# A change to a kernel

A Trainium2 kernel in raw Bass. Each change is traced through the code before it is run; then its result is given, and at the end why.

## The inputs

From the reference program:

~~~python
kernel_name = 'mk_macaron_d2_jaxref_r8_512e28'
~~~

The reference program's inputs, by name, type and shape:

~~~text
L0_attn_x: float32 [2, 512, 256]
L0_attn_Wq: float32 [256, 256]
L0_attn_bq: float32 [256]
L0_attn_Wk: float32 [64, 256]
L0_attn_bk: float32 [64]
L0_attn_Wv: float32 [64, 256]
L0_attn_bv: float32 [64]
L0_attn_Wo: float32 [256, 256]
L0_attn_bo: float32 [256]
L0_ffn_classifier_w: float32 [12, 256]
L0_ffn_e_score_correction_bias: float32 [12]
L0_ffn_gate_w: float32 [8, 128, 256]
L0_ffn_up_w: float32 [8, 128, 256]
L0_ffn_down_w: float32 [8, 256, 128]
L1_attn_W_qkvz: float32 [256, 12288]
L1_attn_W_ba: float32 [256, 64]
L1_attn_conv_weight: float32 [8192, 1, 4]
L1_attn_A_log: float32 [32]
L1_attn_dt_bias: float32 [32]
L1_attn_norm_weight: float32 [128]
L1_attn_W_out: float32 [4096, 256]
L1_ffn_gate_w: float32 [256, 8]
L1_ffn_gate_b: float32 [8]
L1_ffn_fc1_w: float32 [8, 256, 1024]
L1_ffn_fc1_b: float32 [8, 1024]
L1_ffn_fc2_w: float32 [8, 1024, 256]
L1_ffn_fc2_b: float32 [8, 256]
L1_ffn_alpha: float32 [8]
~~~

## The kernel

This version passes the check below. Parts that the changes do not touch are left out, as marked.

~~~python
from contextlib import ExitStack, contextmanager
import numpy as np
import concourse.bass as bass
from concourse import mybir
ALU = mybir.AluOpType
ACT = mybir.ActivationFunctionType
F32 = mybir.dt.float32
U32 = mybir.dt.uint32
BF16 = mybir.dt.bfloat16
AX_X = mybir.AxisListType.X
P = 128
BANK = 512
B, T, D = 2, 512, 256
# ... lines 14 to 24 left out
HK, HV, DK = 16, 32, 128
GRP = HV // HK
C = 64
NCH = T // C
# ... lines 29 to 131 left out
def moe_zero(nc, m, tag, clsT, bias, gateT, upT, downT, iota_in):
    with ExitStack() as ctx:
# ... lines 134 to 152 left out
        silu = [sb(f"silu{s}", [P, BANK]) for s in range(2)]
# ... lines 154 to 182 left out
        def _(act):
# ... lines 184 to 186 left out
            with act.Fori(0, STEPS) as i:
                for u in range(UNITS):
                    act.wait_ge(gu_ready, i * UNITS + (u + 1))
                    act.wait_ge(h_ready, i * UNITS + (u - 1 + H_FREE))
                    nc.scalar.activation(silu[u % 2][:], gate_b[u % 2], ACT.Silu).then_inc(silu_ready, 1)
# ... lines 192 to 226 left out
        def _(dve):
# ... lines 228 to 250 left out
            def hidden(i, u):
                dve.wait_ge(silu_ready, i * UNITS + (u + 1))
                dve.wait_ge(y_ready, i * 2 * UNITS + (2 * u - 2 + Y_FREE))
                nc.vector.tensor_tensor(h[u % 2][:], silu[u % 2][:], up_b[u % 2], ALU.mult).then_inc(h_ready, 1)
            def accumulate(i, u):
                half = u % 2
                dve.wait_ge(acc_done, i * 2 * UNITS + (2 * u + A_FREE))
                for p in range(2):
                    dve.wait_ge(y_ready, i * 2 * UNITS + (2 * u + p + 1 + Y_FREE))
                    for q in range(2):
                        t = half * HT + 2 * p + q
                        last = nc.vector.scalar_tensor_tensor(
# ... lines 263 to 885 left out
            pe.wait_ge(cum_c, 1)
            cum = cf[:, :, K_CUM, :]
            for n, sel in enumerate((last, last0, last1)):
                pe.matmul(ps[:, 3 + n, 0:HK * NBC], sel[:], cum, start=True, stop=True).then_inc(last_r, 1)
        @block.scalar
        def _(act):
            ln.scalar(act, [ps[:, 4], ps[:, 5]])
            act.wait_ge(az, 1)
            nc.scalar.activation(e[:], z[:], ACT.Abs).then_inc(abs_r, 1)
            act.wait_ge(loaded, 16 * LOADS)
            nc.scalar.activation(neg_a[:], neg_a[:], ACT.Exp).then_inc(expd, 1)
            nc.scalar.activation(braw[:], braw[:], ACT.Exp, scale=-1.0).then_inc(expd, 1)
            act.wait_ge(abs_r, 1)
            nc.scalar.activation(e[:], e[:], ACT.Exp, scale=-1.0).then_inc(expd, 1)
            act.wait_ge(lnd, 1)
            nc.scalar.activation(u[:], u[:], ACT.Ln).then_inc(lnd, 1)
            act.wait_ge(args, 4)
            for k in (K_GE, K_KD, K_GL, K_GL + 1):
                nc.scalar.activation(cf[:, :, k, :], cf[:, :, k, :], ACT.Exp).then_inc(args, 1)
        @block.vector
        def _(dve):
            ln.vector(dve)
            chain = Chain(dve, chain_sem)
            dve.wait_ge(ba_ready, 1)
            dve.wait_ge(loaded, 16 * LOADS)
            for h in range(GRP):
                for j in range(2):
                    src = ps[h * C:(h + 1) * C, j, :].rearrange("p (n k v) -> p k n v", k=HK, v=2 * GRP)
                    rows, cols = slice(h * C, (h + 1) * C), slice(8 * j, 8 * j + 8)
                    chain(nc.vector.tensor_copy(braw[rows, :, cols], src[:, :, :, h]))
                    chain(nc.vector.tensor_tensor(z[rows, :, cols], src[:, :, :, GRP + h],
                                                  dt[rows, :, None].broadcast_to([C, HK, 8]), ALU.add))
            nc.vector.tensor_scalar(t1[:], z[:], 0.0, None, ALU.max).then_inc(az, 1)
            dve.wait_ge(expd, 3)
            chain(nc.vector.tensor_scalar(braw[:], braw[:], 1.0, None, ALU.add))
            chain(nc.vector.reciprocal(cf[:, :, K_BETA, :], braw[:]))
            chain(nc.vector.tensor_scalar(cf[:, :, K_NBETA, :], cf[:, :, K_BETA, :], -1.0, None, ALU.mult))
            chain(nc.vector.tensor_scalar(neg_a[:], neg_a[:], -1.0, None, ALU.mult))
            chain(nc.vector.tensor_scalar(u[:], e[:], 1.0, None, ALU.add))
            nc.vector.tensor_scalar(um1[:], u[:], -1.0, None, ALU.add).then_inc(lnd, 1)
            dve.wait_ge(lnd, 2)
            chain(nc.vector.tensor_scalar(z[:], um1[:], 0.0, None, ALU.is_equal))
            chain(nc.vector.tensor_tensor(z[:], z[:], e[:], ALU.mult))
            chain(nc.vector.tensor_scalar(um1[:], um1[:], 1e-30, None, ALU.max))
            chain(nc.vector.reciprocal(um1[:], um1[:]))
            chain(nc.vector.tensor_tensor(e[:], e[:], um1[:], ALU.mult))
            chain(nc.vector.tensor_tensor(u[:], u[:], e[:], ALU.mult))
            chain(nc.vector.tensor_tensor(u[:], u[:], z[:], ALU.add))
            chain(nc.vector.tensor_tensor(u[:], u[:], t1[:], ALU.add))
            nc.vector.tensor_tensor(g[:], u[:], neg_a[:, :, None].broadcast_to([P, HK, NBC]), ALU.mult).then_inc(g_r, 1)
            dve.wait_ge(cum_r, 1)
            grid = lambda bank: ps[:, bank, 0:HK * NBC].rearrange("p (k n) -> p k n", k=HK)
            nc.vector.tensor_copy(cf[:, :, K_CUM, :], grid(2)).then_inc(cum_c, 1)
            dve.wait_ge(last_r, 3)
            dve.wait_ge(cum_c, 1)
            chain(nc.vector.tensor_tensor(t1[:], grid(3), cf[:, :, K_CUM, :], ALU.subtract))
            clip = lambda out, in_: nc.vector.tensor_scalar(out, in_, -CLIP, CLIP, ALU.max, ALU.min)
            clip(cf[:, :, K_KD, :], t1[:]).then_inc(args, 1)
            clip(cf[:, :, K_GE, :], cf[:, :, K_CUM, :]).then_inc(args, 1)
            clip(cf[:, :, K_GL, :], grid(4)).then_inc(args, 1)
            clip(cf[:, :, K_GL + 1, :], grid(5)).then_inc(args, 1)
            dve.wait_ge(args, 8)
            chain(nc.vector.tensor_scalar(cf[:, :, K_NGE, :], cf[:, :, K_GE, :], -1.0, None, ALU.mult))
TILES_N = 6
W_COL = (1, 0, 2, 3, 4, 5)
CONV_COL = (1, 0, 2, 3)
(C_BETA2, C_NBETA2, C_KNORM, C_QEPS) = range(KINDS, KINDS + 4)
def prepare_order(j):
# ... lines 954 to 960 stand in the diff
    yield ("lower", j, c)
def pair_order(done, build, front, extra=[[]] * 8):
    def both(name, *a):
        return [(name, build[0], build[1] + n, *a) for n in range(2)] if build else []
    def ahead(n, name):
        return [(name, front[0], front[1] + n)] if front else []
    def through(n, name):
        return [(name, done[0], done[1] + n)] if done else []
    yield from through(0, "read_state")
    yield from both("start")
    yield from both("z", 0)
    yield from extra[0]
    yield from through(0, "new_values")
    yield from both("e", 0)
    yield from extra[1]
    yield from both("z", 1)
    yield from through(0, "update")
    yield from both("e", 1)
    yield from extra[2]
    yield from through(1, "read_state")
    yield from both("z", 2)
    yield from ahead(0, "turn")
    yield from through(1, "new_values")
    yield from both("e", 2)
    yield from ahead(0, "gram")
    yield from extra[3]
    yield from through(1, "update")
    yield from ahead(0, "decay")
    yield from both("z", 3)
    yield from ahead(1, "turn")
    yield from extra[4]
    yield from both("e", 3)
    yield from ahead(1, "gram")
    yield from extra[5]
    yield from ahead(1, "decay")
    yield from both("z", 4)
    yield from extra[6]
    yield from both("e", 4)
    yield from ahead(0, "lower")
    yield from extra[7]
def early_order(j):
    return [[("proj", j, 0, "A")], [("proj", j, 1, "C")], [], [("proj", j, 2, "A"), ("tap", j, 0, 0)],
            [("proj", j, 3, "C"), ("tap", j, 0, 1)], [], [], []]
def body_order(last):
    for j in range(2):
        prep = not (last and j == 1)
        early = early_order(j + 2) if not last else [[]] * 8
        q = j + 1
        PR = lambda n, bank: [("proj", q, n, bank)] if prep else []
        TP = lambda u, *ns: [("tap", q, u, n) for n in ns] if prep else []
        SL = lambda *us: [("silu", q, u) for u in us] if prep else []
        NM = lambda *ns: [("norms", q, n) for n in ns] if prep else []
        OUT = lambda name, *ns: [(name, j, n) for n in ns]
        yield from pair_order((j, 0), (j, 2), (j, 4), [
            TP(0, 2), PR(4, "C") + TP(0, 3), [], PR(5, "A") + TP(1, 0), TP(1, 1), PR(6, "A") + SL("k0"),
# ... lines 1016 to 1024 stand in the diff
               + OUT("project_out", 1, 2, 3)]
        yield from pair_order((j, 6), (q, 0) if prep else None, (q, 2) if prep else None,
                              [x + y for x, y in zip(early, out)])
def delta_net(nc, m, tag, W_qkvz, W_ba, conv_w, A_log, dt_bias, norm_w, W_out, table, compact):
    with ExitStack() as ctx:
        coef = ctx.enter_context(nc.sbuf_tensor(f"{tag}_coef", [P, HK, KINDS, NBC], F32))
        delta_gates(nc, m, tag + "g", W_ba, A_log, dt_bias, table, coef)
        sb = lambda name, shape, dt=F32: ctx.enter_context(nc.sbuf_tensor(f"{tag}_{name}", shape, dt))
        sem = ctx.enter_context(semaphores(nc, tag))
        ps = ctx.enter_context(nc.psum_tensor(f"{tag}_ps", [P, 8, BANK], F32))
        w = sb("w", [P, KD, NCOL])
        cw = sb("cw", [P, 4, CONV])
        wout = sb("wout", [P, GRP, D])
        nw = sb("nw", [P, 1])
        raw = sb("raw", [P, 4, B, CONV - 1 + T])
        cv = sb("cv", [P, 4, B, T])
        sq = cv[:, 0:2]
        roots = sb("roots", [P, NBC])
        recips = sb("recips", [P, NBC])
        beta_rk = sb("beta_rk", [P, NBC])
        slots = lambda name, shape: [sb(f"{name}{s}", shape) for s in range(2)]
        cf = slots("cf", [P, KINDS + 4, NBC])
        vv = slots("vv", [P, B, NCH, GRP, C])
        zt = slots("zt", [P, NCH, B, DK])
        qkkq = slots("qkkq", [P, B, NCH, 4, C])
        ones = sb("ones", [P, 1])
        eye2, cap, strict, m1, m1t = (sb(n, [P, C]) for n in ("eye2", "cap", "strict", "m1", "m1t"))
        mz = [sb(f"mz{n}", [P, C]) for n in range(LEVELS)]
        four = lambda name, n=P: [sb(f"{name}{s}", [P, B, n]) for s in range(4)]
        kdk, vt, intra, winv = four("kdk"), four("vt"), four("intra", C), four("winv", C)
        two = lambda name: [sb(f"{name}{s}", [P, B, C]) for s in range(2)]
        x0, ex, ge, bi, w0, zi, nbs = (two(n) for n in ("x0", "ex", "ge", "bi", "w0", "zi", "nbs"))
        ai = sb("ai", [P, 2, B, C])
        wt = [sb(f"wt{s}", [P, 2, B, C]) for s in range(2)]
        wv, vp, qs = (sb(n, [P, B, P]) for n in ("wv", "vp", "qs"))
        state = sb("state", [P, B, GRP, DK])
        kept = sb("kept", [P, B, GRP, DK])
        o = sb("o", [P, NCH, B, DK])
        squared = [sb(f"squared{s}", [P, 2 * B, DK]) for s in range(2)]
        ssq = sb("ssq", [P, NBC])
        rms = sb("rms", [P, NBC])
        oT = m.xn[:].rearrange("p t d -> p (t d)").rearrange("p (h b c n) -> p h b c n", h=GRP, b=B, c=NCH)
        FREE = 8
        pe_sems = "pj ss_r A_r B_r C_r D0_r Z_r E_r PK_r PQ_r V_r SP_r I_r ot_r yp".split()
        act_sems = "ev X_e sl srt A_e E_x AI_r WT_r qs_r vp_r sq_r srt2 oT_r".split()
        dve_sems = "cvd sm_r cf_r B_e X_r C_e T2_r Zi_r w_r S_r of_r ssq_r ms_r on_r y_done chain".split()
        pool_sems = "nb_r EN_r BI_r W0_r kept_r oz_r".split()
        s_ = {n: sem(n) for n in pe_sems + act_sems + dve_sems + pool_sems}
        const_loaded, w_loaded, cw_loaded, wout_loaded, pad = (sem(n) for n in (
            "const_loaded", "w_loaded", "cw_loaded", "wout_loaded", "pad"))
        block = ctx.enter_context(nc.Block())
        bank = [ps[:, n, :] for n in range(8)]
        bA, bB, bC, bF = bank[2], bank[3], bank[4], bank[7]
        bD = [bank[5], bank[6]]
        pairs = lambda t: t.rearrange("p (b n) -> p b n", b=B)
        over_b = lambda t: t[:, None, :].broadcast_to([P, B, C])
        half = lambda h: slice(h * C, (h + 1) * C)
        eye_of = lambda h: m.ident[half(h), half(h)]
        thirds = lambda bank, n: bank[:, n * P:(n + 1) * P].rearrange("p (b n) -> p b n", b=B)
        block_of = lambda bank, n, b, h: bank[half(h), n * P + b * C:n * P + (b + 1) * C]
        CONSTS = 5 + LEVELS + 1
        LOOPS = HK // 2 - 1
        def wait(eng, name, count):
            if not (isinstance(count, int) and count <= 0):
                eng.wait_ge(s_[name], count + FREE)
        def start_counts(eng, names):
            for name in names:
# ... lines 1092 to 1099 left out
                so_far.update(at_first)
            for t in body_order(True):
                step(LOOPS, *t)
        head = lambda i, j: i * 2 + j
        chunk = lambda i, j, c: i * 16 + (8 * j + c)
        pair_count = lambda i, j, c: i * 8 + (4 * j + c // 2)
        stateful = lambda i, j, c: i * 14 + (7 * j + c)
        level = lambda i, j, c, l: i * 80 + ((4 * j + c // 2) * 10 + 2 * l + c % 2)
        cols = lambda f, kind, c: f[:, kind, B * c:B * c + B][:, :, None].broadcast_to([P, B, C])
        col = lambda f, kind, c, b: f[:, kind, B * c + b:B * c + b + 1]
        part = lambda b: slice(b * P, (b + 1) * P)
        at = lambda f, b, c, n: qkkq[f][:, b, c, n:n + 2].rearrange("p k n -> p (k n)")
        q_k, k_k, k_q = (lambda f, b, c, n=n: at(f, b, c, n) for n in range(3))
        added_to_state = ps[:, 0:2, 0:2 * P].rearrange("p h (b n) -> p b h n", b=B)
        whole = lambda t, b, c: t[:, b, c].rearrange("p h n -> p (h n)")
        @block.sync
        def _(sp):
            sp.dma_start(nw[:], norm_w.rearrange("(p a) -> p a", a=1)).then_inc(const_loaded, 16)
            for tile, n in ([(eye2, H_EYE), (cap, H_CAP), (strict, H_STRICT), (m1, H_M1), (m1t, H_M1T)]
                            + [(mz[l], H_MZ + l) for l in range(LEVELS)]):
                sp.dma_start(tile[:], half_const(compact, n)).then_inc(const_loaded, 16)
            def load_in(kh):
                wait(sp, "pj", kh * 12)
                sp.dma_start(w[:], W_qkvz[:, bass.ds(kh * NCOL, NCOL)].rearrange("(k p) n -> p k n", p=P)).then_inc(w_loaded, 16)
                wait(sp, "cvd", kh * 4)
                sp.dma_start(cw[:], conv_w[bass.ds(kh, 1)].rearrange("a p c t -> p (a c) t")).then_inc(cw_loaded, 16)
            def load_out(kh):
                wait(sp, "yp", kh * 4)
                sp.dma_start(wout[:], W_out[bass.ds(kh * GRP * DK, GRP * DK), :].rearrange("(h p) d -> p h d", p=P)).then_inc(wout_loaded, 16)
            load_in(0)
            load_in(1)
            with sp.Fori(0, HK - 2) as kh:
                load_out(kh)
                load_in(kh + 2)
            load_out(HK - 2)
            load_out(HK - 1)
        @block.tensor
        def _(pe):
            so_far = {"turn": 0, "gram": 0, "lower": 0, "proj": 0, "turn_out": 0}
            last_bank = [None]
            def step(i, name, j, *a):
                kh = head(i, j)
                if name == "proj":
                    mth = a[0]
                    u, b = mth // 2, mth % 2
                    if mth == 0:
                        pe.wait_ge(w_loaded, kh * 16 + 16)
                    where = a[1]
                    wait(pe, "ev", kh * 12 + (mth if where == last_bank[0] else mth - 1))
                    last_bank[0] = where
                    if where == "A":
                        wait(pe, "A_e", i * 16 + so_far["turn"])
                        wait(pe, "AI_r", i * 8 + so_far["lower"])
                    else:
                        wait(pe, "C_e", i * 16 + so_far["gram"])
                    to = bA if where == "A" else bC
                    if u < 4:
                        for k in range(KD):
                            mm = pe.matmul(to, w[:, k, W_COL[u] * P:(W_COL[u] + 1) * P],
                                           m.xnT[:, k, b * T:(b + 1) * T], start=(k == 0), stop=(k == KD - 1))
                    else:
                        for n in range(2 * B):
                            c, b = 2 * (mth - 8) + n // B, n % B
                            for k in range(KD):
                                for h in range(GRP):
                                    mm = pe.matmul(to[half(h), part(n)], m.xnT[:, k, b * T + c * C:b * T + (c + 1) * C],
                                                   w[:, k, W_COL[4 + h] * P:(W_COL[4 + h] + 1) * P], start=(k == 0), stop=(k == KD - 1))
                    mm.then_inc(s_["pj"], 1)
# ... lines 1168 to 1174 stand in the diff
                        c, b = n // B, n % B
                        for u in range(2):
                            for h in range(GRP):
                                mm = pe.matmul(bB[h * C:(h + 1) * C, u * NBC + n:u * NBC + n + 1],
                                               sq[:, u, b, c * C:(c + 1) * C], ones[:], start=True, stop=True)
                    if quarter == 3:
                        mm.then_inc(s_["ss_r"], 1)
                elif name == "turn":
# ... lines 1183 to 1189 stand in the diff
                    wait(pe, "ev", i * 24 + so_far["proj"])
                    wait(pe, "AI_r", i * 8 + so_far["lower"])
                    for b in range(B):
                        pe.transpose(bA[:, part(b)], k_k(f, b, c), m.ident[:])
                    for b in range(B):
                        mm = pe.transpose(bA[:, part(2 + b)], whole(vv[f], b, c), m.ident[:])
                    mm.then_inc(s_["A_r"], 1)
                    wait(pe, "B_e", n)
                    wait(pe, "oT_r", i * 8 + so_far["turn_out"])
                    for b in range(B):
                        for h in range(GRP):
                            mm = pe.matmul(block_of(bB, 2, b, h), col(cf[f], K_CUM, c, b)[half(h)].broadcast_to([C, C]), eye_of(h),
                                           start=True, stop=True)
                    mm.then_inc(s_["B_r"], 1)
                elif name == "gram":
                    c, = a
                    f = j % 2
                    wait(pe, "C_e", chunk(i, j, c))
                    wait(pe, "ev", i * 24 + so_far["proj"])
                    for b in range(B):
                        mm = pe.matmul(bC[:, part(b)], k_k(f, b, c), k_q(f, b, c), start=True, stop=True)
                    mm.then_inc(s_["C_r"], 1)
                elif name == "lower":
                    c, = a
                    wait(pe, "A_e", i * 16 + so_far["turn"])
                    wait(pe, "ev", i * 24 + so_far["proj"])
                    wait(pe, "BI_r", chunk(i, j, c) + 2)
                    for n in range(2):
                        for b in range(B):
                            for h in range(GRP):
                                mm = pe.matmul(block_of(bA, n, b, h), bi[n][half(h), b, :], eye_of(h), start=True, stop=True)
                    mm.then_inc(s_["D0_r"], 1)
                elif name == "z":
                    c, l = a
                    s = c % 2
                    if l == 0:
                        wait(pe, "AI_r", pair_count(i, j, c) + 1)
                        wait(pe, "W0_r", chunk(i, j, c) + 1)
                        wait(pe, "WT_r", level(i, j, c, 0) - 1)
                    else:
                        wait(pe, "WT_r", level(i, j, c, l - 1) + 1)
                    inverse = wt[s][:, 0] if l else w0[s]
                    for b in range(B):
                        for h in range(GRP):
                            mm = pe.matmul(block_of(bD[s], 0, b, h), ai[half(h), s, b, :], inverse[half(h), b, :], start=True, stop=True)
                    mm.then_inc(s_["Z_r"], 1)
                elif name == "e":
                    c, l = a
                    s = c % 2
                    if l == 0:
                        wait(pe, "T2_r", chunk(i, j, c) + 1)
                    wait(pe, "Zi_r", level(i, j, c, l) + 1)
                    for b in range(B):
                        for h in range(GRP):
                            mm = pe.matmul(block_of(bD[s], 1, b, h), wt[s][half(h), 1, b, :], zi[s][half(h), b, :], start=True, stop=True)
                    if l < LEVELS - 1:
                        for b in range(B):
                            for h in range(GRP):
                                mm = pe.matmul(block_of(bD[s], 2, b, h), zi[s][half(h), b, :], wt[s][half(h), 1, b, :],
                                               start=True, stop=True)
                    mm.then_inc(s_["E_r"], 1)
                elif name == "read_state":
                    c, = a
                    if c:
                        f = j % 2
                        wait(pe, "S_r", stateful(i, j, c))
                        for b in range(B):
                            for h in range(GRP):
# ... lines 1258 to 1273 left out
                    right = wv if c else vt[0]
                    for b in range(B):
                        for h in range(GRP):
                            mm = pe.matmul(bF[half(h), part(b)], winv[c % 4][half(h), b, :], right[half(h), b, :], start=True, stop=True)
                    mm.then_inc(s_["V_r"], 1)
                elif name == "update":
                    c, = a
                    wait(pe, "vp_r", chunk(i, j, c) + 1)
                    if c < NCH - 1:
                        if c == 0:
                            wait(pe, "y_done", kh * 4)
                        else:
                            wait(pe, "qs_r", stateful(i, j, c))
                        for b in range(B):
                            for h in range(GRP):
                                rows = slice(h * C, (h + 1) * C)
                                mm = pe.matmul(bank[h][:, part(b)], kdk[c % 4][rows, b, :], vp[rows, b, :], start=True, stop=True)
                        mm.then_inc(s_["SP_r"], 1)
                    for b in range(B):
                        for h in range(GRP):
                            mm = pe.matmul(bF[half(h), part(2 + b)], intra[c % 4][half(h), b, :], vp[half(h), b, :],
                                           start=True, stop=True)
                    mm.then_inc(s_["I_r"], 1)
                elif name == "turn_out":
                    n, = a
                    if n == 0:
                        wait(pe, "B_e", i * 16 + so_far["turn"])
                        wait(pe, "of_r", chunk(i, j, NCH))
                    else:
                        wait(pe, "oT_r", kh * 4 + (n - 1))
                    wait(pe, "on_r", kh * 4 + (n + 1))
                    for k in range(4):
                        mm = pe.transpose((bB, bF)[n % 2][:, part(k)], o[:, 2 * n + k // B, k % B, :], m.ident[:])
                    mm.then_inc(s_["ot_r"], 1)
                elif name == "project_out":
                    n, = a
                    wait(pe, "oT_r", kh * 4 + (n + 1))
                    if n == 0:
                        pe.wait_ge(wout_loaded, kh * 16 + 16)
                    wait(pe, "y_done", kh * 4 + (n - 1))
                    for q in range(2):
                        for h in range(GRP):
                            tokens = oT[:, h].rearrange("p b c n -> p (b c n)")[:, part(n + q * NCH // 2)]
                            mm = pe.matmul(bank[n % 2][:, q * D:(q + 1) * D], tokens, wout[:, h, :], start=(h == 0), stop=(h == GRP - 1))
                    mm.then_inc(s_["yp"], 1)
            start_counts(pe, pe_sems)
            pe.wait_ge(const_loaded, 16 * CONSTS)
            pe.wait_ge(pad, 1)
            def counted(i, name, *a):
                step(i, name, *a)
                if name in so_far:
                    so_far[name] += 1
            run(pe, counted, so_far)
        @block.scalar
        def _(act):
            copy = lambda out, in_, **kw: nc.scalar.activation(out, in_, ACT.Copy, **kw)
            def step(i, name, j, *a):
                kh, f = head(i, j), j % 2
                if name == "proj":
                    mth = a[0]
                    u, b = mth // 2, mth % 2
                    wait(act, "pj", kh * 12 + (mth + 1))
                    if mth == 0:
                        wait(act, "cvd", kh * 4)
                    source = bA if a[1] == "A" else bC
                    if u < 4:
                        copy(raw[:, u, b, CONV - 1:], source).then_inc(s_["ev"], 1)
                    else:
# ... lines 1342 to 1352 stand in the diff
                    by_chunk = lambda t: t.rearrange("p (c n) -> p c n", c=NCH)
                    if what[0] == "k":
                        b = int(what[1])
                        wait(act, "cvd", kh * 4 + 1)
                        nc.scalar.activation(qkkq[f][:, b, :, 1:3], by_chunk(cv[:, 0, b])[:, :, None, :].broadcast_to([P, NCH, GRP, C]),
                                             ACT.Silu).then_inc(s_["X_e"], 1)
                        wait(act, "X_e", kh * 3 + (b + 1))
                        nc.scalar.activation(by_chunk(sq[:, 0, b]), qkkq[f][:, b, :, 1, :], ACT.Square).then_inc(s_["sl"], 1)
                    elif what == "q":
                        wait(act, "cvd", kh * 4 + 2)
                        every = cv[:, 1].rearrange("p b (c n) -> p (b c) n", c=NCH)
                        q_twice = qkkq[f][:].rearrange("p b c k n -> p (b c) k n")[:, :, 0:4:3, :]
                        nc.scalar.activation(q_twice, every[:, :, None, :].broadcast_to([P, NBC, 2, C]), ACT.Silu).then_inc(s_["X_e"], 1)
                        wait(act, "X_e", kh * 3 + 3)
                        nc.scalar.activation(sq[:, 1].rearrange("p b (c n) -> p (b c) n", c=NCH),
# ... lines 1368 to 1373 stand in the diff
                elif name == "norm_roots":
                    wait(act, "sm_r", kh + 1)
                    nc.scalar.activation(roots[:], roots[:], ACT.Sqrt).then_inc(s_["srt"], 1)
                elif name == "turn":
                    c, = a
                    n = chunk(i, j, c)
                    if c == 0:
                        wait(act, "cf_r", kh + 1)
                    wait(act, "A_r", n + 1)
                    wait(act, "I_r", n - 3)
                    for b in range(B):
                        copy(kdk[c % 4][:, b, :], bA[:, part(b)], scale=col(cf[f], K_KD, c, b))
                    for b in range(B):
                        last = copy(vt[c % 4][:, b, :], bA[:, part(2 + b)], scale=col(cf[f], C_KNORM, c, b))
                    last.then_inc(s_["A_e"], 1)
                elif name == "gram":
                    c, = a
                    n = chunk(i, j, c)
                    wait(act, "X_r", n + 1)
                    wait(act, "C_e", n - 1)
                    nc.scalar.activation(ex[c % 2][:], x0[c % 2][:], ACT.Exp).then_inc(s_["E_x"], 1)
                elif name == "lower":
                    c, = a
                    wait(act, "D0_r", pair_count(i, j, c) + 1)
                    wait(act, "Z_r", level(i, j, c, 0))
                    copy(ai[:], bA[:, 0:2 * P].rearrange("p (s b n) -> p s b n", s=2, b=B)).then_inc(s_["AI_r"], 1)
                elif name == "e":
                    c, l = a
                    s = c % 2
                    wait(act, "E_r", level(i, j, c, l) + 1)
                    if l < LEVELS - 1:
                        copy(wt[s][:], bD[s][:, P:3 * P].rearrange("p (a b n) -> p a b n", a=2, b=B)).then_inc(s_["WT_r"], 1)
                    else:
                        copy(winv[c % 4][:], thirds(bD[s], 1)).then_inc(s_["WT_r"], 1)
                elif name == "read_state":
                    c, = a
                    if c:
                        wait(act, "PQ_r", stateful(i, j, c))
                        wait(act, "of_r", chunk(i, j, c))
                        for b in range(B):
                            last = copy(qs[:, b, :], bank[1][:, part(2 + b)], scale=col(cf[f], K_GE, c, b))
                        last.then_inc(s_["qs_r"], 1)
                elif name == "new_values":
                    c, = a
                    n = chunk(i, j, c)
                    wait(act, "V_r", n + 1)
                    wait(act, "I_r", n)
                    for b in range(B):
                        last = copy(vp[:, b, :], bF[:, part(b)], scale=col(cf[f], C_BETA2, c, b))
                    last.then_inc(s_["vp_r"], 1)
                    if c % 2 and c > 1:
                        squares(i, j, (c - 3) // 2)
                elif name == "out_squares":
                    squares(i, j, NCH // 2 - 1)
                elif name == "out_norm":
                    wait(act, "ms_r", kh + 1)
                    nc.scalar.activation(rms[:], rms[:], ACT.Sqrt).then_inc(s_["srt2"], 1)
                elif name == "turn_out":
                    n, = a
                    wait(act, "ot_r", kh * 4 + (n + 1))
                    if n == 0:
                        wait(act, "yp", kh * 4)
                    for b in range(B):
                        src = (bB, bF)[n % 2].rearrange("p (c b h t) -> p b h c t", c=2, b=B, h=GRP)[:, b]
                        last = copy(oT[:, :, b, 2 * n:2 * n + 2, :], src, scale=nw[:, 0:1])
                    last.then_inc(s_["oT_r"], 1)
            def squares(i, j, n):
                kh = head(i, j)
                wait(act, "oz_r", chunk(i, j, 2 * n + 2))
                wait(act, "ssq_r", kh * 4 + (n - 1))
                nc.scalar.activation(squared[n % 2][:], o[:, 2 * n:2 * n + 2].rearrange("p c b n -> p (c b) n"),
                                     ACT.Square).then_inc(s_["sq_r"], 1)
            start_counts(act, act_sems)
            act.wait_ge(const_loaded, 16 * CONSTS)
            act.wait_ge(pad, 1)
            run(act, step)
        @block.gpsimd
        def _(pool):
            def step(i, name, j, *a):
                kh, f = head(i, j), j % 2
                if name == "turn":
                    c, = a
                    if c == 0:
                        wait(pool, "cf_r", kh + 1)
                    wait(pool, "C_e", chunk(i, j, c) - 1)
                    nc.gpsimd.tensor_tensor(nbs[c % 2][:], over_b(strict), cols(cf[f], C_NBETA2, c), ALU.mult).then_inc(s_["nb_r"], 1)
                elif name == "gram":
                    c, = a
                    s, n = c % 2, chunk(i, j, c)
                    wait(pool, "E_x", n + 1)
                    wait(pool, "nb_r", n + 1)
                    nc.gpsimd.tensor_tensor(nbs[s][:], nbs[s][:], ex[s][:], ALU.mult).then_inc(s_["EN_r"], 1)
                elif name == "decay":
                    c, = a
                    s, n = c % 2, chunk(i, j, c)
                    wait(pool, "C_e", n + 1)
                    wait(pool, "D0_r", pair_count(i, j, c))
                    nc.gpsimd.tensor_tensor(bi[s][:], ge[s][:], over_b(eye2), ALU.add).then_inc(s_["BI_r"], 1)
                    wait(pool, "BI_r", n + 1)
                    wait(pool, "Z_r", level(i, j, c, 0) - 9)
                    nc.gpsimd.tensor_tensor(w0[s][:], bi[s][:], over_b(m1t), ALU.mult).then_inc(s_["W0_r"], 1)
                elif name == "read_state":
                    c, = a
                    if 0 < c < NCH - 1:
                        wait(pool, "S_r", stateful(i, j, c))
                        last_decay = cf[f][:, K_GL:K_GL + GRP, B * c:B * c + B].rearrange("p h b -> p b h")[:, :, :, None]
                        nc.gpsimd.tensor_tensor(kept[:], state[:], last_decay.broadcast_to([P, B, GRP, DK]), ALU.mult).then_inc(s_["kept_r"], 1)
# ... lines 1481 to 1487 stand in the diff
            nc.gpsimd.memset(raw[:, :, :, 0:CONV - 1], 0.0)
            nc.gpsimd.memset(ones[:], 1.0).then_inc(pad, 1)
            pool.wait_ge(const_loaded, 16 * CONSTS)
            run(pool, step)
        @block.vector
        def _(dve):
            links = {"chain": 0}
            LINKS = 4 * (CONV - 1) + 3 + 1
            def link(instruction):
                instruction.then_inc(s_["chain"], 1)
                links["chain"] += 1
            def chained(i):
                wait(dve, "chain", i * (2 * LINKS) + links["chain"])
            def chain(i, j, instruction):
                link(instruction)
                chained(i)
            def sum_squares(kh, n):
                wait(dve, "sq_r", kh * 4 + (n + 1))
                nc.vector.tensor_reduce(ssq[:, 2 * B * n:2 * B * (n + 1)], squared[n % 2][:], AX_X, ALU.add).then_inc(s_["ssq_r"], 1)
            def step(i, name, j, *a):
                kh, f = head(i, j), j % 2
                if name == "tap":
                    u, tap = a
                    g = CONV_COL[u]
                    if tap == 0:
# ... lines 1513 to 1519 stand in the diff
                        ins = nc.vector.scalar_tensor_tensor(out=cv[:, u], in0=raw[:, u, :, tap:tap + T], scalar=cw[:, g, tap:tap + 1],
                                                             in1=cv[:, u], op0=ALU.mult, op1=ALU.add)
                    if tap < CONV - 1:
                        link(ins)
                    else:
                        ins.then_inc(s_["cvd"], 1)
                elif name == "norms" and a[0] == 3:
                    wait(dve, "ss_r", kh + 1)
                    nc.vector.tensor_scalar(roots[:], bB[:, 0:NBC], 1e-6, None, ALU.add)
                    nc.vector.tensor_scalar(cf[f][:, C_QEPS, :], bB[:, NBC:2 * NBC], 1e-6, float(DK) * 1e-6, ALU.add,
                                            ALU.mult).then_inc(s_["sm_r"], 1)
                elif name == "coefs":
                    wait(dve, "srt", kh + 1)
                    wait(dve, "I_r", chunk(i, j, 0) - 8)
                    wait(dve, "nb_r", chunk(i, j, 0) - 8)
                    nc.vector.tensor_copy(cf[f][:, 0:KINDS, :], coef[:, bass.ds(kh, 1)].rearrange("p a k n -> p (a k) n"))
                    nc.vector.tensor_copy(cf[f][:, C_KNORM, :], roots[:])
                    chain(i, j, nc.vector.reciprocal(recips[:], roots[:]))
                    chain(i, j, nc.vector.tensor_tensor(beta_rk[:], cf[f][:, K_BETA, :], recips[:], ALU.mult))
                    chain(i, j, nc.vector.tensor_tensor(cf[f][:, C_BETA2, :], beta_rk[:], recips[:], ALU.mult))
                    nc.vector.tensor_scalar(cf[f][:, C_NBETA2, :], cf[f][:, C_BETA2, :], -1.0, None, ALU.mult).then_inc(s_["cf_r"], 1)
                elif name == "turn":
                    c, = a
                    s, n = c % 2, chunk(i, j, c)
                    if c == 0:
                        wait(dve, "cf_r", kh + 1)
                    wait(dve, "B_r", n + 1)
                    wait(dve, "E_x", n - 1)
                    nc.vector.tensor_tensor(x0[s][:], thirds(bB, 2), cols(cf[f], K_CUM, c), ALU.subtract).then_inc(s_["B_e"], 1)
                    wait(dve, "B_e", n + 1)
                    nc.vector.scalar_tensor_tensor(out=x0[s][:], in0=x0[s][:], scalar=-CLIP, in1=over_b(cap),
                                                   op0=ALU.max, op1=ALU.min).then_inc(s_["X_r"], 1)
                elif name == "decay":
                    c, = a
                    s, n = c % 2, chunk(i, j, c)
                    wait(dve, "E_x", n + 1)
                    wait(dve, "C_r", n + 1)
                    wait(dve, "I_r", n - 3)
                    k_and_q = bC[:, 0:2 * P].rearrange("p (b j n) -> p b j n", b=B, j=2)
                    nc.vector.tensor_tensor(intra[c % 4][:], k_and_q[:, :, 1], ex[s][:], ALU.mult)
                    wait(dve, "EN_r", n + 1)
                    wait(dve, "BI_r", n - 1)
                    nc.vector.tensor_tensor(ge[s][:], k_and_q[:, :, 0], nbs[s][:], ALU.mult).then_inc(s_["C_e"], 1)
                elif name == "start":
                    c, = a
                    s = c % 2
                    wait(dve, "AI_r", pair_count(i, j, c) + 1)
                    wait(dve, "E_r", level(i, j, c, 0) - 1)
                    nc.vector.tensor_tensor(wt[s][:, 1], ai[:, s], over_b(m1), ALU.mult).then_inc(s_["T2_r"], 1)
                elif name == "z":
                    c, l = a
                    s = c % 2
                    wait(dve, "Z_r", level(i, j, c, l) + 1)
                    if l:
                        wait(dve, "E_r", level(i, j, c, l - 1) + 1)
                    nc.vector.tensor_tensor(zi[s][:], thirds(bD[s], 0), over_b(mz[l]), ALU.mult).then_inc(s_["Zi_r"], 1)
                elif name == "read_state":
                    c, = a
                    if c:
                        wait(dve, "PK_r", stateful(i, j, c))
                        wait(dve, "A_e", chunk(i, j, c) + 1)
                        wait(dve, "V_r", chunk(i, j, c))
                        for b in range(B):
                            last = nc.vector.scalar_tensor_tensor(out=wv[:, b, :], in0=bank[0][:, part(b)], scalar=col(cf[f], K_NGE, c, b),
                                                                  in1=vt[c % 4][:, b, :], op0=ALU.mult, op1=ALU.add)
                        last.then_inc(s_["w_r"], 1)
                elif name == "update":
# ... lines 1587 to 1673 left out
~~~

## The check

Each version is built for the chip and then run in the instruction-level simulator with its race detector on. The run must end, and the outputs must be finite and agree with the reference within bounds. A version can fail by a data race, a semaphore race, a deadlock, NaN or inf, wrong values, a read of memory that it has not written, or a refusal by the build. The simulator fills memory that was never written with NaN and refuses most reads of bytes that still belong to an earlier tile.

## Change 1, to the kernel above

~~~diff
--- before.py
+++ after.py
@@ -954,7 +954,7 @@
     for u in range(4):
         yield from [("proj", j, 2 * u, "A"), ("proj", j, 2 * u + 1, "C")] + [("tap", j, u, n) for n in range(CONV)]
     yield from [("silu", j, u) for u in ("k0", "k1", "q")] + [("proj", j, m, "AC"[m % 2]) for m in range(8, 12)]
-    yield from [("norms", j, n) for n in range(4)] + [("norm_roots", j), ("coefs", j)] + [("silu", j, u) for u in ("v0", "v1")]
+    yield from [("norms", j, n) for n in range(4)] + [("norm_roots", j), ("coefs", j)] + [("silu", j, u) for u in ("v0", "v1", "z0", "z1")]
 def front_order(j, c):
     for cc in (c, c + 1):
         yield from [("turn", j, cc), ("gram", j, cc), ("decay", j, cc)]
@@ -1016,9 +1016,9 @@
             TP(1, 2), PR(7, "C") + TP(1, 3) + SL("k1")])
         yield from pair_order((j, 2), (j, 4), (j, 6), [
             PR(8, "A") + TP(2, 0), PR(9, "C") + SL("q"), TP(2, 1), PR(10, "A") + TP(2, 2), TP(2, 3),
-            PR(11, "A") + SL("v0"), TP(3, 0) + NM(0), TP(3, 1) + NM(1, 2)])
+            PR(11, "A") + SL("v0"), TP(3, 0) + NM(0), TP(3, 1) + NM(1, 2) + SL("z0")])
         yield from pair_order((j, 4), (j, 6), (q, 0) if prep else None, [
-            TP(3, 2) + NM(3), ([("norm_roots", q)] if prep else []) + TP(3, 3),
+            TP(3, 2) + NM(3), ([("norm_roots", q)] if prep else []) + TP(3, 3) + SL("z1"),
             ([("coefs", q)] if prep else []) + SL("v1"), [], [], [], [], []])
         out = [[], [], [], [], [], [("out_squares", j)], [("out_norm", j)] + OUT("scale_out", 0, 1),
                OUT("turn_out", 0) + OUT("scale_out", 2, 3) + OUT("turn_out", 1, 2) + OUT("project_out", 0) + OUT("turn_out", 3)
@@ -1168,7 +1168,7 @@
                 elif name == "norms":
                     quarter, = a
                     if quarter == 0:
-                        wait(pe, "sl", kh * 5 + 3)
+                        wait(pe, "sl", kh * 7 + 3)
                         wait(pe, "B_e", i * 16 + so_far["turn"])
                         wait(pe, "oT_r", i * 8 + so_far["turn_out"])
                     for n in range(quarter * 4, quarter * 4 + 4):
@@ -1183,7 +1183,7 @@
                     c, = a
                     n, f = chunk(i, j, c), j % 2
                     if c == 0:
-                        wait(pe, "sl", kh * 5 + 5)
+                        wait(pe, "sl", kh * 7 + 5)
                         wait(pe, "cf_r", kh + 1)
                         wait(pe, "sm_r", kh + 1)
                     wait(pe, "A_e", n)
@@ -1342,11 +1342,10 @@
                         if mth == 8:
                             wait(act, "oz_r", chunk(i, j, 0) - 8)
                         n = mth - 8
-                        nc.scalar.activation(zt[f][:, 2 * n:2 * n + 2], source.rearrange("p (c b n) -> p c b n", c=2, b=B),
-                                             ACT.Silu).then_inc(s_["ev"], 1)
+                        copy(zt[f][:, 2 * n:2 * n + 2], source.rearrange("p (c b n) -> p c b n", c=2, b=B)).then_inc(s_["ev"], 1)
                 elif name == "silu":
                     what, = a
-                    u = {"k": 0, "q": 1, "v": 2}[what[0]]
+                    u = {"k": 0, "q": 1, "v": 2, "z": 4}[what[0]]
                     if what == "k0":
                         wait(act, "I_r", chunk(i, j, 0) - 8)
                         wait(act, "ss_r", kh)
@@ -1368,6 +1367,11 @@
                                              qkkq[f][:].rearrange("p b c k n -> p (b c) k n")[:, :, 0, :], ACT.Square).then_inc(s_["sl"], 1)
                     else:
                         h = int(what[1])
+                        if what[0] == "z":
+                            wait(act, "ev", kh * 12 + (10 + 2 * h))
+                            z_half = zt[f][:, 4 * h:4 * h + 4]
+                            nc.scalar.activation(z_half, z_half, ACT.Silu).then_inc(s_["sl"], 1)
+                            return
                         wait(act, "cvd", kh * 4 + (3 + h))
                         nc.scalar.activation(vv[f][:, :, :, h, :].rearrange("p b c n -> p (b c) n"),
                                              cv[:, 2 + h].rearrange("p b (c n) -> p (b c) n", c=NCH), ACT.Silu).then_inc(s_["sl"], 1)
@@ -1481,7 +1485,7 @@
                 elif name == "update":
                     c, = a
                     if c == 0:
-                        wait(pool, "ev", kh * 12 + 12)
+                        wait(pool, "sl", kh * 7 + 7)
                     wait(pool, "of_r", chunk(i, j, c) + 1)
                     nc.gpsimd.tensor_tensor(o[:, c], o[:, c], zt[f][:, c], ALU.mult).then_inc(s_["oz_r"], 1)
             start_counts(pool, pool_sems)
@@ -1513,7 +1517,7 @@
                         wait(dve, "ev", kh * 12 + 2 * (u + 1))
                         if u == 0:
                             dve.wait_ge(cw_loaded, kh * 16 + 16)
-                            wait(dve, "sl", kh * 5)
+                            wait(dve, "sl", kh * 7)
                         ins = nc.vector.tensor_scalar(cv[:, u], raw[:, u, :, 0:T], cw[:, g, 0:1], None, ALU.mult)
                     else:
                         chained(i)
~~~

### Trace

1. The diff, hunk by hunk.
 - `prepare_order`: the prologue's silu list becomes v0, v1, z0, z1.
 - `body_order`: `SL("z0")` is added in the last extra of the (j, 2) pair. `SL("z1")` is added in extra[1] of the (j, 4) pair. `SL("v1")` stays in extra[2] of that pair.
 - PE norms: the wait on `sl` changes from kh*5+3 to kh*7+3.
 - PE turn, c == 0: the wait on `sl` changes from kh*5+5 to kh*7+5.
 - ACT proj, mth 8 to 11: a Copy from PSUM bank A or C into `zt[f]` replaces the Silu; `ev` is still incremented.
 - ACT silu: a new "z" branch runs Silu in place on half of `zt[f]`, waits on `ev` and increments `sl`.
 - Pool update, c == 0: `sl` >= kh*7+7 replaces `ev` >= kh*12+12.
 - DVE tap, u == 0, tap == 0: kh*5 becomes kh*7.

2. Number of `sl` increments per head. k0 gives one and k1 gives one (the Square after each), q one, v0 one, v1 one, z0 one, z1 one. The total is 7, so a stride of 7 per head is right. With 16 heads the count stays near 112 plus FREE.

3. Is the in-place z Silu ordered after its copies? The copies for mth 8 and 9 write `zt[f][:, 2*n:2*n+2]` for n = 0, 1, which is chunks 0 to 3. z0 waits `ev` >= kh*12+10, met when mth 0 to 9 are done, and touches `4*h:4*h+4` = 0:4. z1 waits for 12 and touches 4:8, written by mth 10 and 11. In the schedule PR(10) and PR(11) precede z1 and PR(9) precedes z0, so ACT is not made to wait for its own later instruction. The wait `ev` on the same engine closes the read after write.

4. New operands. The z Silu is SBUF to SBUF with identical access patterns in and out, and the Copy reads a 512-column bank as before. `u = {... "z": 4}` only adds a key. The `return` leaves `step` before the v branch. Nothing here is illegal.

5. Old readers of `zt[f]`. Before mth 8 ACT still waits `oz_r` >= chunk(i, j, 0) - 8, and z0 and z1 come later on the same queue, so the write after read stays covered. Pool's update reads `zt[f][:, c]` after `sl` >= kh*7+7. All seven increments of the head are needed for that in any order, so z0 and z1 are both complete.

6. Norms: kh*7+3. In both orders the first three increments of a head are k0, k1, q. PE's matmuls read `sq`, which exactly these wrote. Threshold 3 still means what it meant.

7. DVE tap at kh*7. Tap (j+2, 0, 0) comes from `early_order` in the (j, 6) pair, after all seven silus of head j+1 were issued in the (j, 2) and (j, 4) pairs. The count kh*7 requires every earlier head to be finished, so `cv` is not overwritten early and no cycle forms.

8. Turn: kh*7+5. PE reads both halves of `vv[f]` here: `pe.transpose(bA[:, part(2 + b)], whole(vv[f], b, c), m.ident[:])`, where `whole` takes all h. h = 0 is written by v0 and h = 1 by v1. Prologue order: k0, k1, q, v0, v1, so 5 means v1 is finished; correct for heads 0 and whatever else the prologue prepares.

9. Body order, for head q = j+1, e.g. i = 0, j = 0, kh = 1, base 7. First pair: k0 makes 8 and k1 makes 9. Second pair: q makes 10, v0 (extra[5]) makes 11, z0 (extra[7]) makes 12. Third pair: z1 (extra[1]) makes 13, v1 (extra[2]) makes 14. The turn waits for 7+5 = 12, plus FREE. That is met by z0, before v1 has even been issued on ACT. The increment count no longer stands for v1.

10. Does another wait on PE cover v1? The turn for (q, 0) is `ahead(0, "turn")` in the third pair, after `both("z", 2)`. The waits before the transposes are examined in turn.
 - `cf_r` kh+1: from DVE's coefs, which waits `srt`. On ACT, norm_roots stands in extra[1], before z1 and v1. DVE's coefs therefore does not follow v1.
 - `sm_r`: DVE's norms, earlier still.
 - `A_e` n: ACT's turn for chunk (j, 7), in the second pair.
 - `AI_r` with `so_far["lower"]`: the last lower, for (j, 6), is at the end of the second pair.
 - `ev` with `so_far["proj"]`: the last proj is PR(11), in the second pair; the third pair holds none.

11. Do earlier PE steps in the third pair carry the order? z at level 2 waits `WT_r` of level 1, given by ACT's `both("e", 1)`, which comes before extra[2] and so before v1. Update of chunk 4 waits `vp_r` and `qs_r` of chunk 4, ACT steps earlier than v1. read_state of chunk 5 prints `S_r`, from DVE's state update; some lines after it are left out. The next ACT increment after v1 is `qs_r` of chunk 5, which follows `PQ_r` that PE's read_state itself produces, so that step cannot require it first. No printed route runs from v1 to the transposes.

12. Can DVE's own progress order it? Taps (3, 3) give `cvd` for v1 and precede coefs on DVE, so v1's input is ready when coefs starts. That lets v1 and coefs run side by side on two engines; neither waits for the other. The Trainium skill's overview states that engines run in parallel and synchronize only through semaphores, so ACT's write of `vv[f][:, :, :, 1, :]` and PE's read are unordered.

13. Consequence. `vv[1]` for head 1, and likewise `vv[0]` for head 2, may be read while ACT writes it or before, returning an older head's or unwritten data. The happy timing, where PE is late because it waits for `cf_r` and z level 2, hides wrong numbers but does not provide an order.

14. Weighing. The z copies, the in-place Silu, Pool's wait, the norms and the tap thresholds all hold. The fault is the turn's threshold of 5, valid in the prologue's order and not in the body's, where z0 and z1 go ahead of v1. The missing order exists on every schedule, at the first turn of the second head. Forecast: the race detector reports a write on ACT (v1 Silu into `vv`) against PE's transpose read; wrong values would be second in line if the detector stayed silent.

Verdict before the run: it fails with a data race (chance of passing: 7 in 100).

### Result

The version failed with a data race.

~~~text
RaceCondition: Single-core race (core 0)
READ(dn_vv1) without proper synchronization with prior op WRITE(dn_vv1) which is Activation instruction #450, but this READ is only synchronized with Activation instructions through #449.
Prior Instruction I-24075 : ACT Activation wait:S[dn_cvd]>=16 out=[dt.float32@dn_vv1_set+64:[[2048, 128], [128, 16], [1, 64]]] in=[dt.float32@dn_cv_set+3072:[[4096, 128], [1, 1024]], 0, 1, 0] func=ActivationFunctionType.Silu  update:S[dn_sl]++1
Current Instruction I-6303 :  PE Matmult out=[dt.float32@dn_ps_set+1280:[[4096, 128], [1, 128]]] in=[dt.float32@ident_set:[[128, 128], [1, 128]], dt.float32@dn_vv1_set:[[2048, 128], [1, 128]]] start_tensor_calc=True stop_tensor_calc=True is_transpose=True tile_size=(128, 128) tile_position=(0, 0) 
~~~

## Trying a fix

Step 9 found it. Instruction #450 is that step's v1 Silu: cvd >= 16 is 4+4+FREE at kh = 1, and its output at offset 64 is the h = 1 half of vv1. I-6303 is the turn's transpose. The turn needs all seven increments.

~~~diff
--- before.py
+++ after.py
@@ -1184,5 +1184,5 @@
                     n, f = chunk(i, j, c), j % 2
                     if c == 0:
-                        wait(pe, "sl", kh * 7 + 5)
+                        wait(pe, "sl", kh * 7 + 7)
                         wait(pe, "cf_r", kh + 1)
                         wait(pe, "sm_r", kh + 1)
~~~

With kh * 7 + 7 the turn follows v1 in both orders: v1 is fifth in the prologue and seventh in the body. z0, z1 and v1 all precede the turn on ACT, and their inputs come from earlier projections and taps, so no cycle should form; the turn waited for v1 before the change too. The norms threshold 3, Pool's 7 and the tap's kh * 7 still fit. What remains is a fault in left-out lines or a hidden second race. Chance of passing: 93 in 100.

The patched version passed the check.

The run confirms that a turn counting all seven increments passes the check; it was not run on a chip. The patch cures the fault. "The turn needs all seven increments" is too strong: it needs v1, seventh in the body but fifth in the prologue, where the turn now also waits for z0 and z1, an overlap given up. Issuing both z silus after v1 in `body_order`, with threshold 5 kept, is another place to mend; it was not run.

## Why change 1 failed

Semaphore `sl` only counts, so a threshold stands for a write that raises `sl` only if that write is among the first so many increments in every issue order. The rule follows from the printed waits and issue orders, and the race report shows it for `v1`; the Trainium skill's overview says engines run in parallel, ordered only by semaphores. The kernel before the change was protected because each head had five increments with v1 last. A chip could read stale or half-written `vv1`; the failing version was not run on one.

The trace in hindsight. The forecast was right, with the right cause. Step 9 decided it, and the patched version bears it out. Steps 10 to 12, finding no other route to v1, agree with the race report.

Step 7 has a false detail: "all seven silus of head j+1 were issued in the (j, 2) and (j, 4) pairs". k0 and k1 are issued in the (j, 0) pair, and the other five in those two. The conclusion about the tap stands.

Step 11 noted left-out lines in read_state; the report settles that they do not order v1. That timing "hides wrong numbers" in step 13 is not shown by a run.

To carry over. When increments are added to a shared counting semaphore, removed or moved in its order, recheck each partial threshold against the producer's issue order in every schedule, prologue and loop body alike, to see which increment meets it.
